# A change to a kernel

A Trainium2 kernel in Tile for eight cores. Each change is traced through the code before it is run; then its result is given, and at the end why.

## The inputs

From the reference program:

~~~python
kernel_name = 'mk_early_fusion_d1_tok_img1024_r4_64d3b9'
~~~

The reference program's inputs, by name, type and shape, before any split over the cores:

~~~text
x: bfloat16 [8, 512, 256, 4]
txt: bfloat16 [8, 77, 256]
L0_tok_weight: bfloat16 [256, 4]
L0_tok_weighted_sum: bfloat16 [256, 256]
L0_attn_in_proj_weight: bfloat16 [768, 256]
L0_attn_in_proj_bias: bfloat16 [768]
L0_attn_logit_scale: bfloat16 [16, 1, 1]
L0_attn_head_scale: bfloat16 [16, 1, 1]
L0_attn_out_w: bfloat16 [256, 256]
L0_attn_out_b: bfloat16 [256]
L0_ffn_gamma1: bfloat16 [256]
L0_ffn_Wq: bfloat16 [256, 256]
L0_ffn_bq: bfloat16 [256]
L0_ffn_Wdown: bfloat16 [256, 64]
L0_ffn_bdown: bfloat16 [64]
L0_ffn_Wup: bfloat16 [64, 512]
L0_ffn_bup: bfloat16 [512]
L0_ffn_Wo: bfloat16 [256, 256]
L0_ffn_bo: bfloat16 [256]
L0_ffn_gamma2: bfloat16 [256]
L0_ffn_Wg: bfloat16 [256, 8]
L0_ffn_bg: bfloat16 [8]
L0_ffn_We: bfloat16 [8, 256, 256]
~~~

## The kernel

This version passes the check below.

~~~python
import math
import numpy as np
import ml_dtypes
import concourse.bass as bass
import concourse.tile as tile
from concourse import mybir
F32 = mybir.dt.float32
BF16 = mybir.dt.bfloat16
AF = mybir.ActivationFunctionType
OP = mybir.AluOpType
AX = mybir.AxisListType
NEG = -1.0e30
NT = 5
SKEW = 3
GROUPS = [list(range(8))]
def input_shard_spec():
    return {"x": (None, ("core_a", "core_b", "hbm"), None, None)}
def _const_table():
    t = np.zeros((128, 128 + 128 + 64), np.float32)
    t[:, 0:128] = np.eye(128)
    t[:, 128:256] = 1.0
    p = np.arange(128)
    n4 = (p % 32) // 8
    par = (p % 32) // 16
    for c in range(4):
        t[:, 256 + c] = (n4 == c) * 1.0
        t[:, 272 + c] = np.where(n4 == c, 0.0, NEG)
    for c in range(2):
        t[:, 288 + c] = (par == c) * 1.0
        t[:, 304 + c] = np.where(par == c, 0.0, NEG)
    return t.astype(ml_dtypes.bfloat16)
def kernel(tc, ins, outs):
    nc = tc.nc
    out = outs[0]
    x = ins["x"]
    txt = ins["txt"]
    from contextlib import ExitStack
    with ExitStack() as st:
        cp = st.enter_context(tc.tile_pool(name="consts", bufs=1))
        wk = st.enter_context(tc.tile_pool(name="work", bufs=3))
        dp = st.enter_context(tc.tile_pool(name="dram", bufs=5, space=bass.MemoryType.DRAM))
        pt = st.enter_context(tc.tile_pool(name="ptr", bufs=2, space=bass.MemoryType.PSUM))
        pm = st.enter_context(tc.tile_pool(name="pmm", bufs=3, space=bass.MemoryType.PSUM))
        ps = st.enter_context(tc.tile_pool(name="psc", bufs=2, space=bass.MemoryType.PSUM))
        pa = st.enter_context(tc.tile_pool(name="pav", bufs=1, space=bass.MemoryType.PSUM))
        def ct(shape, dt, name):
            return cp.tile(shape, dt, name=name)
        def wt(shape, dt, name, bufs=None):
            return wk.tile(shape, dt, name=name, tag=name)
        def psum_t():
            return pt.tile([128, 1024], BF16, name="trp", tag="trp")
        def psum_m():
            return pm.tile([128, 512], F32, name="mmp", tag="mmp")
        nc.scalar.preload_act_table_set("natural_log_exp_and_others")
        pid = nc.sync.partition_id()
        cst = ct([128, 320], BF16, "cst")
        ctab = nc.inline_tensor(_const_table(), name="ctab")
        nc.sync.dma_start(cst[:], ctab[:])
        ident = cst[:, 0:128]
        ones = cst[:, 128:256]
        ht = [ct([128, 256], BF16, "htxt")]
        nc.gpsimd.memset(ht[0][:], 0.0)
        start = nc.s_assert_within(pid * 10 - (pid // 7) * 3, 0, 67)
        nc.sync.dma_start(ht[0][0:80, :], txt[:, bass.ds(start, 10), :].rearrange("b n f -> n b f"))
        win_raw = ct([128, 6, 256], BF16, "win_raw")
        nc.sync.dma_start(win_raw[:], ins["L0_attn_in_proj_weight"][:, :].rearrange("(c p) f -> p c f", p=128))
        xs = []
        for tt in range(4):
            xt = ct([128, 1024], BF16, f"x{tt}")
            for n in range(16):
                pass
            nc.sync.dma_start(
                xt[:],
                x[:, tt * 16:(tt + 1) * 16, :, :].rearrange("b n i d -> n b (i d)"),
            )
            xs.append(xt)
        ws_raw = ct([128, 2, 256], BF16, "ws_raw")
        nc.sync.dma_start(ws_raw[:], ins["L0_tok_weighted_sum"][:, :].rearrange("(c p) i -> p c i", p=128))
        tw_raw = ct([128, 2, 4], BF16, "tw_raw")
        nc.sync.dma_start(tw_raw[:], ins["L0_tok_weight"][:, :].rearrange("(c p) d -> p c d", p=128))
        wout_raw = ct([128, 2, 256], BF16, "wout_raw")
        nc.sync.dma_start(wout_raw[:], ins["L0_attn_out_w"][:, :].rearrange("(c p) f -> p c f", p=128))
        w2 = ct([128, 2, 768], BF16, "w2")
        nc.sync.dma_start(w2[:, :, 0:256], ins["L0_ffn_Wq"][:, :].rearrange("(c p) f -> p c f", p=128))
        wdown_raw = ct([128, 2, 64], BF16, "wdown_raw")
        nc.sync.dma_start(wdown_raw[:], ins["L0_ffn_Wdown"][:, :].rearrange("(c p) f -> p c f", p=128))
        wup = ct([64, 512], BF16, "wup")
        nc.sync.dma_start(wup[:], ins["L0_ffn_Wup"][:, :])
        wo = ct([128, 2, 256], BF16, "wo")
        nc.sync.dma_start(wo[:], ins["L0_ffn_Wo"][:, :].rearrange("(c p) f -> p c f", p=128))
        wg = ct([128, 2, 8], BF16, "wg")
        nc.sync.dma_start(wg[:], ins["L0_ffn_Wg"][:, :].rearrange("(c p) e -> p c e", p=128))
        we = ct([128, 8, 2, 256], BF16, "we")
        nc.sync.dma_start(we[:], ins["L0_ffn_We"][:, :, :].rearrange("e (c p) f -> p e c f", p=128))
        brow = ct([128, 2056], BF16, "brow")
        nc.gpsimd.memset(brow[:], 0.0)
        def rowload(dst, name, n):
            nc.gpsimd.dma_start(dst, ins[name][:].rearrange("(a f) -> a f", a=1))
        rowload(brow[0:1, 0:768], "L0_attn_in_proj_bias", 768)
        rowload(brow[0:1, 768:1024], "L0_attn_out_b", 256)
        rowload(brow[0:1, 1024:1280], "L0_ffn_bq", 256)
        rowload(brow[0:1, 1792:2048], "L0_ffn_bo", 256)
        rowload(brow[0:1, 2048:2056], "L0_ffn_bg", 8)
        bup = ct([1, 512], BF16, "bup")
        rowload(bup[:], "L0_ffn_bup", 512)
        bdown = ct([64, 1], BF16, "bdown")
        nc.gpsimd.dma_start(bdown[:], ins["L0_ffn_bdown"][:].rearrange("(p a) -> p a", a=1))
        gam_raw = ct([128, 4], BF16, "gam_raw")
        nc.gpsimd.dma_start(gam_raw[:, 0:2], ins["L0_ffn_gamma1"][:].rearrange("(c p) -> p c", p=128))
        nc.gpsimd.dma_start(gam_raw[:, 2:4], ins["L0_ffn_gamma2"][:].rearrange("(c p) -> p c", p=128))
        hs_raw = ct([1, 32], BF16, "hs_raw")
        nc.gpsimd.dma_start(hs_raw[:, 0:16], ins["L0_attn_head_scale"][:, :, :].rearrange("h a b -> (a b) h"))
        nc.gpsimd.dma_start(hs_raw[:, 16:32], ins["L0_attn_logit_scale"][:, :, :].rearrange("h a b -> (a b) h"))
        gam = ct([128, 4], F32, "gam")
        nc.vector.tensor_copy(gam[:], gam_raw[:])
        kc = ct([128, 4], F32, "kc")
        nc.vector.memset(kc[:, 0:1], 1e-5)
        nc.vector.memset(kc[:, 1:2], 1e-11)
        nc.vector.memset(kc[:, 2:3], 1e-6)
        hb = psum_m()
        nc.tensor.matmul(hb[:, 0:32], lhsT=ones[0:1, :], rhs=hs_raw[0:1, :], start=True, stop=True)
        lsadd = ct([128, 32], F32, "lsadd")
        LN17 = 0.5 * 17.0 * math.log(2.0)
        nc.vector.tensor_scalar(lsadd[:, 0:16], hb[:, 16:32], math.log(1.0 / 0.01), LN17, OP.min, OP.add)
        nc.vector.memset(lsadd[:, 16:32], LN17)
        hsb = ct([128, 16], F32, "hsb")
        nc.vector.tensor_copy(hsb[:], hb[:, 0:16])
        winT = ct([128, 2, 768], BF16, "winT")
        for kk in range(2):
            tp = psum_t()
            for r in range(6):
                nc.tensor.transpose(tp[:, r * 128:(r + 1) * 128], win_raw[:, r, kk * 128:(kk + 1) * 128], ident)
            if kk == 0:
                nc.scalar.copy(winT[:, kk, :], tp[:, 0:768])
            else:
                nc.vector.tensor_copy(winT[:, kk, :], tp[:, 0:768])
        tw = ct([128, 2, 4], F32, "tw")
        nc.vector.tensor_copy(tw[:], tw_raw[:])
        diag = ct([128, 2, 4, 128], BF16, "diag")
        for oc in range(2):
            for d in range(4):
                nc.vector.tensor_scalar(diag[:, oc, d, :], ident, tw[:, oc, d:d + 1], None, OP.mult)
        wtok = ct([128, 2, 4, 256], BF16, "wtok")
        for ih in range(2):
            for oc in range(2):
                mp = psum_m()
                nc.tensor.matmul(mp[:], lhsT=ws_raw[:, oc, ih * 128:(ih + 1) * 128],
                                 rhs=diag[:, oc].rearrange("p d o -> p (d o)"), start=True, stop=True)
                dst = wtok[:, ih, :, oc * 128:(oc + 1) * 128]
                src = mp[:].rearrange("p (d o) -> p d o", d=4)
                if oc == 0:
                    nc.scalar.copy(dst, src)
                else:
                    nc.vector.tensor_copy(dst, src)
        woutT = ct([128, 2, 256], BF16, "woutT")
        tp = psum_t()
        for kk in range(2):
            for r in range(2):
                nc.tensor.transpose(tp[:, kk * 256 + r * 128:kk * 256 + (r + 1) * 128],
                                    wout_raw[:, r, kk * 128:(kk + 1) * 128], ident)
        nc.scalar.copy(woutT[:].rearrange("p c f -> p (c f)"), tp[:, 0:512])
        tp = psum_t()
        wdT = ct([64, 256], BF16, "wdT")
        for kk in range(2):
            nc.tensor.transpose(tp[0:64, kk * 128:(kk + 1) * 128], wdown_raw[:, kk, :], ident)
        nc.vector.tensor_copy(wdT[:], tp[0:64, 0:256])
        for kk in range(2):
            mp = psum_m()
            nc.tensor.matmul(mp[:], lhsT=wdT[:, kk * 128:(kk + 1) * 128], rhs=wup[:], start=True, stop=True)
            v4 = mp[:].rearrange("p (h t d) -> p t h d", t=2, d=16)
            nc.scalar.copy(w2[:, kk, 256:768].rearrange("p (t h d) -> p t h d", t=2, d=16), v4)
        mp = psum_m()
        nc.tensor.matmul(mp[0:1, :], lhsT=bdown[:], rhs=wup[:], start=True, stop=False)
        nc.tensor.matmul(mp[0:1, :], lhsT=ones[0:1, 0:1], rhs=bup[:], start=False, stop=True)
        nc.scalar.copy(brow[0:1, 1280:1792].rearrange("p (t h d) -> p t h d", t=2, d=16),
                       mp[0:1, :].rearrange("p (h t d) -> p t h d", t=2, d=16))
        NB = 3
        qkp1, qkp2, vp1, vb2 = [], [], [], []
        for b in range(NB):
            t1 = ct([128, 32, 32], BF16, f"qkp1_{b}")
            nc.gpsimd.tensor_copy(t1[:, 0:16, 16:32], cst[:, 256:272].unsqueeze(1).to_broadcast([128, 16, 16]))
            nc.gpsimd.tensor_copy(t1[:, 16:32, 16:32], cst[:, 272:288].unsqueeze(1).to_broadcast([128, 16, 16]))
            qkp1.append(t1)
            t2 = ct([128, 32, 32], BF16, f"qkp2_{b}")
            nc.gpsimd.tensor_copy(t2[:, 0:16, 16:32], cst[:, 288:304].unsqueeze(1).to_broadcast([128, 16, 16]))
            nc.gpsimd.tensor_copy(t2[:, 16:32, 16:32], cst[:, 304:320].unsqueeze(1).to_broadcast([128, 16, 16]))
            qkp2.append(t2)
            t3 = ct([128, 16, 18], BF16, f"vp1_{b}")
            nc.gpsimd.memset(t3[:], 1.0)
            vp1.append(t3)
            t4 = ct([128, 16, 18], BF16, f"vb2_{b}")
            nc.gpsimd.memset(t4[:], 1.0)
            vb2.append(t4)
        def transpose256(src, dst, scale=None):
            tp = psum_t()
            for kk in range(2):
                nc.tensor.transpose(tp[:, kk * 128:(kk + 1) * 128], src[:, kk * 128:(kk + 1) * 128], ident)
            if scale is None:
                nc.scalar.copy(dst[:].rearrange("p c t -> p (c t)"), tp[:, 0:256])
            else:
                for kk in range(2):
                    nc.scalar.activation(dst[:, kk, :], tp[:, kk * 128:(kk + 1) * 128], AF.Copy,
                                         scale=scale[:, kk:kk + 1])
        def softmax_av(S, Vt, scale, name):
            mx = wt([128, 16], F32, name + "mx")
            S3 = S[:].rearrange("p (a m) -> p a m", a=16)
            nc.vector.reduce_max(mx[:], S3, axis=AX.X)
            sm = wt([128, 16, 32], F32, name + "sm")
            nc.vector.tensor_tensor(sm[:], S3, mx[:].unsqueeze(2).to_broadcast([128, 16, 32]), OP.subtract)
            p = wt([128, 16, 32], BF16, name + "p")
            nc.scalar.activation(p[:], sm[:], AF.Exp, scale=scale)
            pT = wt([128, 16, 32], BF16, name + "pT")
            nc.vector.transpose(pT[:].rearrange("p a m -> p (a m)"), p[:].rearrange("p a m -> p (a m)"))
            av = pa.tile([128, 512], F32, name="avp", tag="avp")
            av3 = av[:, 0:16 * 20].rearrange("p (a d) -> p a d", d=20)
            for a in range(16):
                for j in range(4):
                    sl = slice(32 * j, 32 * j + 32)
                    nc.tensor.matmul(av3[sl, a, 0:17], lhsT=pT[sl, a, :], rhs=Vt[sl, a, 0:17],
                                     start=True, stop=True)
            rec = wt([128, 16], F32, name + "rec")
            nc.vector.reciprocal(rec[:], av3[:, :, 16])
            o = wt([128, 16, 16], BF16, name + "o")
            nc.vector.tensor_tensor(o[:], av3[:, :, 0:16], rec[:].unsqueeze(2).to_broadcast([128, 16, 16]), OP.mult)
            return o
        def proj(lhs, rhs, bias, mp, lo, n):
            o = mp[:, lo:lo + n]
            nc.tensor.matmul(o, lhsT=ones, rhs=bias, start=True, stop=False)
            for kk in range(2):
                nc.tensor.matmul(o, lhsT=lhs[:, kk, :], rhs=rhs(kk), start=False, stop=kk == 1)
        def rstd_act(dst, var, bias, scale):
            nc.scalar.activation(dst, var, AF.Ln, bias=bias, scale=scale)
            nc.scalar.activation(dst, dst, AF.Exp, scale=-0.5)
        def run(t):
            b = t % NB
            if t == 0:
                hsb_t = ht[0]
                h = wt([128, 256], F32, "h")
                nc.vector.tensor_copy(h[:], ht[0][:])
                hin = h
            else:
                xr = xs[t - 1][:].rearrange("p (i d) -> p d i", d=4)
                tp = psum_t()
                xT = wt([128, 8, 128], BF16, "xT")
                for ih in range(2):
                    for d in range(4):
                        c = ih * 4 + d
                        nc.tensor.transpose(tp[:, c * 128:(c + 1) * 128], xr[:, d, ih * 128:(ih + 1) * 128], ident)
                nc.scalar.copy(xT[:, 0:4, :].rearrange("p c t -> p (c t)"), tp[:, 0:512])
                nc.vector.tensor_copy(xT[:, 4:8, :].rearrange("p c t -> p (c t)"), tp[:, 512:1024])
                hp = psum_m()
                for c in range(8):
                    nc.tensor.matmul(hp[:, 0:256], lhsT=xT[:, c, :], rhs=wtok[:, c // 4, c % 4, :],
                                     start=c == 0, stop=c == 7)
                h = wt([128, 256], F32, "h")
                nc.scalar.copy(h[:], hp[:, 0:256])
            yield
            bs = wt([128, 6], F32, "bs1")
            nc.vector.bn_stats(bs[:], h[:])
            mv = wt([128, 2], F32, "mv1")
            nc.vector.bn_aggr(mv[:], bs[:])
            rs = wt([128, 1], F32, "rs1")
            rstd_act(rs[:], mv[:, 1:2], kc[:, 0:1], 1.0)
            xn = wt([128, 256], BF16, "xn1")
            nc.vector.tensor_scalar(xn[:], h[:], mv[:, 0:1], rs[:], OP.subtract, OP.mult)
            xnT = wt([128, 2, 128], BF16, "xnT1")
            transpose256(xn, xnT)
            yield
            qk = psum_m()
            proj(xnT, lambda kk: winT[:, kk, 0:512], brow[:, 0:512], qk, 0, 512)
            vv = psum_m()
            proj(xnT, lambda kk: winT[:, kk, 512:768], brow[:, 512:768], vv, 0, 256)
            nc.vector.tensor_tensor(vp1[b][:, :, 0:16], vv[:, 0:256].rearrange("p (h d) -> p h d", d=16),
                                    hsb[:].unsqueeze(2).to_broadcast([128, 16, 16]), OP.mult)
            yield
            sq = wt([128, 32, 16], F32, "sq")
            nc.scalar.activation(sq[:].rearrange("p h d -> p (h d)"), qk[:], AF.Square)
            ssq = wt([128, 32], F32, "ssq")
            nc.vector.reduce_sum(ssq[:], sq[:], axis=AX.X)
            nc.vector.tensor_scalar(ssq[:], ssq[:], 1e-24, None, OP.max)
            lnq = wt([128, 32], F32, "lnq")
            nc.scalar.activation(lnq[:], ssq[:], AF.Ln, scale=float(2 ** 17))
            nc.vector.scalar_tensor_tensor(lnq[:], lnq[:], -0.5, lsadd[:], OP.mult, OP.add)
            rn = wt([128, 32], F32, "rn")
            nc.scalar.activation(rn[:], lnq[:], AF.Exp)
            nc.vector.tensor_tensor(qkp1[b][:, :, 0:16], qk[:].rearrange("p (h d) -> p h d", d=16),
                                    rn[:].unsqueeze(2).to_broadcast([128, 32, 16]), OP.mult)
            qkT = wt([128, 32, 32], BF16, "qkT1")
            nc.vector.transpose(qkT[:].rearrange("p h t -> p (h t)"), qkp1[b][:].rearrange("p h c -> p (h c)"))
            yield
            S = ps.tile([128, 512], F32, name="sp", tag="sp")
            for hh in range(16):
                for j in range(4):
                    sl = slice(32 * j, 32 * j + 32)
                    nc.tensor.matmul(S[sl, hh * 32:(hh + 1) * 32], lhsT=qkT[sl, hh, :], rhs=qkT[sl, 16 + hh, :],
                                     start=True, stop=True)
            yield
            o1 = softmax_av(S, vp1[b], 1.0, "a1")
            yield
            oT = wt([128, 2, 128], BF16, "oT1")
            transpose256(o1[:].rearrange("p h d -> p (h d)"), oT)
            ap = psum_m()
            proj(oT, lambda kk: woutT[:, kk, :], brow[:, 768:1024], ap, 0, 256)
            h2 = wt([128, 256], F32, "h2")
            nc.vector.tensor_tensor(h2[:], ap[:, 0:256], h[:], OP.add)
            yield
            bs2 = wt([128, 6], F32, "bs2")
            nc.vector.bn_stats(bs2[:], h2[:])
            mv2 = wt([128, 2], F32, "mv2")
            nc.vector.bn_aggr(mv2[:], bs2[:])
            r2 = wt([128, 2], F32, "r2")
            nc.scalar.activation(r2[:, 0:1], mv2[:, 1:2], AF.Ln, bias=kc[:, 0:1])
            nc.scalar.activation(r2[:, 1:2], mv2[:, 1:2], AF.Ln, bias=kc[:, 1:2], scale=1.0 + 1e-6)
            nc.scalar.activation(r2[:], r2[:], AF.Exp, scale=-0.5)
            xf = wt([128, 256], F32, "xf")
            nc.vector.tensor_scalar(xf[:], h2[:], mv2[:, 0:1], r2[:, 0:1], OP.subtract, OP.mult)
            h1 = wt([128, 256], BF16, "h1")
            nc.vector.tensor_scalar(h1[:], h2[:], mv2[:, 0:1], r2[:, 1:2], OP.subtract, OP.mult)
            yield
            h1T = wt([128, 2, 128], BF16, "h1T")
            transpose256(h1, h1T, gam[:, 0:2])
            qk2 = psum_m()
            proj(h1T, lambda kk: w2[:, kk, 0:512], brow[:, 1024:1536], qk2, 0, 512)
            v2 = psum_m()
            proj(h1T, lambda kk: w2[:, kk, 512:768], brow[:, 1536:1792], v2, 0, 256)
            nc.scalar.copy(qkp2[b][:, :, 0:16], qk2[:].rearrange("p (h d) -> p h d", d=16))
            v2s = wt([128, 256], BF16, "v2s")
            nc.scalar.copy(v2s[:], v2[:, 0:256])
            vd = dp.tile([16, 8, 256], BF16, name="vd", tag="vd")
            nc.sync.dma_start(vd[:].rearrange("i q f -> q i f"), v2s[:])
            nc.sync.dma_start(vb2[b][:, :, 0:16], vd[:].rearrange("i q (g d) -> (q g) i d", d=16))
            yield
            qkT2 = wt([128, 2, 16, 2, 16], BF16, "qkT2")
            for s_ in range(2):
                nc.vector.transpose(qkT2[:, s_].rearrange("p i t h -> p h t i"),
                                    qkp2[b][:, s_ * 16:(s_ + 1) * 16, :])
            S2 = ps.tile([128, 512], F32, name="sp", tag="sp")
            for i in range(16):
                for j in range(4):
                    sl = slice(32 * j, 32 * j + 32)
                    nc.tensor.matmul(S2[sl, i * 32:(i + 1) * 32], lhsT=qkT2[sl, 0, i].rearrange("p t h -> p (t h)"),
                                     rhs=qkT2[sl, 1, i].rearrange("p t h -> p (t h)"), start=True, stop=True)
            yield
            o2 = softmax_av(S2, vb2[b], 0.25, "a2")
            yield
            o2r = wt([128, 256], BF16, "o2r")
            od = dp.tile([16, 8, 256], BF16, name="od", tag="od")
            nc.sync.dma_start(od[:].rearrange("i q (g d) -> (q g) i d", d=16), o2[:])
            nc.sync.dma_start(o2r[:], od[:].rearrange("i q f -> q i f"))
            yield
            o2T = wt([128, 2, 128], BF16, "o2T")
            transpose256(o2r, o2T)
            wp = psum_m()
            proj(o2T, lambda kk: wo[:, kk, :], brow[:, 1792:2048], wp, 0, 256)
            x2 = wt([128, 256], F32, "x2")
            nc.vector.tensor_tensor(x2[:], wp[:, 0:256], xf[:], OP.add)
            yield
            sq2 = wt([128, 256], F32, "sq2")
            ss2 = wt([128, 1], F32, "ss2")
            nc.scalar.activation(sq2[:], x2[:], AF.Square, accum_out=ss2[:])
            r3 = wt([128, 1], F32, "r3")
            rstd_act(r3[:], ss2[:], kc[:, 2:3], 1.0 / 256.0)
            h3 = wt([128, 256], BF16, "h3")
            nc.vector.tensor_scalar(h3[:], x2[:], r3[:], None, OP.mult)
            yield
            h3T = wt([128, 2, 128], BF16, "h3T")
            transpose256(h3, h3T, gam[:, 2:4])
            gp = psum_m()
            proj(h3T, lambda kk: wg[:, kk, :], brow[:, 2048:2056], gp, 0, 8)
            gm = wt([128, 1], F32, "gm")
            nc.vector.reduce_max(gm[:], gp[:, 0:8], axis=AX.X, negate=True)
            ge = wt([128, 8], F32, "ge")
            gs = wt([128, 1], F32, "gs")
            nc.scalar.activation(ge[:], gp[:, 0:8], AF.Exp, bias=gm[:], accum_out=gs[:])
            gr = wt([128, 1], F32, "gr")
            nc.vector.reciprocal(gr[:], gs[:])
            gt = wt([128, 8], BF16, "gt")
            nc.vector.tensor_scalar(gt[:], ge[:], gr[:], None, OP.mult)
            yield
            gb = wt([128, 8, 128], BF16, "gb")
            for half in range(2):
                gbp = psum_m()
                for e4 in range(4):
                    e = half * 4 + e4
                    nc.tensor.matmul(gbp[:, e4 * 128:(e4 + 1) * 128], lhsT=gt[:, e:e + 1].to_broadcast([128, 128]),
                                     rhs=ident, start=True, stop=True)
                nc.scalar.copy(gb[:, half * 4:half * 4 + 4, :].rearrange("p e t -> p (e t)"), gbp[:])
            hg = wt([128, 2, 8, 128], BF16, "hg")
            for kk in range(2):
                nc.vector.tensor_tensor(hg[:, kk], gb[:], h3T[:, kk:kk + 1, :].to_broadcast([128, 8, 128]), OP.mult)
            base = wt([128, 256], F32, "base")
            nc.gpsimd.tensor_tensor(base[:], h2[:], x2[:], OP.add)
            yield
            mo = psum_m()
            for e in range(8):
                for kk in range(2):
                    nc.tensor.matmul(mo[:, 0:256], lhsT=hg[:, kk, e, :], rhs=we[:, e, kk, :],
                                     start=e == 0 and kk == 0, stop=e == 7 and kk == 1)
            res = wt([128, 256], BF16, "res")
            nc.vector.tensor_tensor(res[:], mo[:, 0:256], base[:], OP.add)
            yield
            every = ct([128, 8, 256], BF16, f"every{t}")
            with tc.collective(replica_groups=GROUPS, shared_outs=[every[:]], sems=1) as cc:
                (recv,) = cc.sems
                inc = cc.remote_dma_broadcast_einops(every[:], res[:], remote_sem=recv, repeat="R p f -> S p R f")
                cc.wait_inc(recv, inc, acquire=[every[:]])
            for r in range(8):
                if t > 0:
                    n0 = r * 64 + (t - 1) * 16
                    nc.sync.dma_start(out[:, n0:n0 + 16, :].rearrange("b n f -> n b f"), every[:, r, :])
                elif r < 7:
                    n0 = 512 + r * 10
                    nc.sync.dma_start(out[:, n0:n0 + 10, :].rearrange("b n f -> n b f"), every[0:80, r, :])
                else:
                    nc.sync.dma_start(out[:, 582:589, :].rearrange("b n f -> n b f"), every[24:80, r, :])
        gens = [run(t) for t in range(NT)]
        NS = 18
        order = sorted([(s_ + SKEW * t, t, s_) for t in range(NT) for s_ in range(NS)])
        for _, t, s_ in order:
            next(gens[t], None)
~~~

## The check

Each version is built for the chip and then run in the instruction-level simulator with its race detector on. The run must end, and the outputs must be finite and agree with the reference within bounds. A version can fail by a data race, a semaphore race, a deadlock, NaN or inf, wrong values, a read of memory that it has not written, or a refusal by the build. The simulator fills memory that was never written with NaN and refuses most reads of bytes that still belong to an earlier tile. Tile gives a tile its slot at its first write; tiles of one tag take their slots in the order in which the code first writes them, while other ready work may be reordered; a deadlock over slots is found when the kernel is built.

## Change 1, to the kernel above

~~~diff
--- before.py
+++ after.py
@@ -16,7 +16,7 @@
 def input_shard_spec():
     return {"x": (None, ("core_a", "core_b", "hbm"), None, None)}
 def _const_table():
-    t = np.zeros((128, 128 + 128 + 64), np.float32)
+    t = np.zeros((128, 128 + 128 + 64 + 256), np.float32)
     t[:, 0:128] = np.eye(128)
     t[:, 128:256] = 1.0
     p = np.arange(128)
@@ -28,6 +28,9 @@
     for c in range(2):
         t[:, 288 + c] = (par == c) * 1.0
         t[:, 304 + c] = np.where(par == c, 0.0, NEG)
+    for c in range(2):
+        for h in range(16):
+            t[h, 320 + c * 128:320 + (c + 1) * 128] = (h == c * 8 + p // 16) * 1.0
     return t.astype(ml_dtypes.bfloat16)
 def kernel(tc, ins, outs):
     nc = tc.nc
@@ -38,6 +41,7 @@
     with ExitStack() as st:
         cp = st.enter_context(tc.tile_pool(name="consts", bufs=1))
         wk = st.enter_context(tc.tile_pool(name="work", bufs=3))
+        ev = st.enter_context(tc.tile_pool(name="evd", bufs=1, space=bass.MemoryType.DRAM))
         dp = st.enter_context(tc.tile_pool(name="dram", bufs=5, space=bass.MemoryType.DRAM))
         pt = st.enter_context(tc.tile_pool(name="ptr", bufs=2, space=bass.MemoryType.PSUM))
         pm = st.enter_context(tc.tile_pool(name="pmm", bufs=3, space=bass.MemoryType.PSUM))
@@ -53,7 +57,7 @@
             return pm.tile([128, 512], F32, name="mmp", tag="mmp")
         nc.scalar.preload_act_table_set("natural_log_exp_and_others")
         pid = nc.sync.partition_id()
-        cst = ct([128, 320], BF16, "cst")
+        cst = ct([128, 576], BF16, "cst")
         ctab = nc.inline_tensor(_const_table(), name="ctab")
         nc.sync.dma_start(cst[:], ctab[:])
         ident = cst[:, 0:128]
@@ -62,69 +66,80 @@
         nc.gpsimd.memset(ht[0][:], 0.0)
         start = nc.s_assert_within(pid * 10 - (pid // 7) * 3, 0, 67)
         nc.sync.dma_start(ht[0][0:80, :], txt[:, bass.ds(start, 10), :].rearrange("b n f -> n b f"))
+        def rows128(name):
+            return ins[name][:, :].rearrange("(c p) f -> p c f", p=128)
+        def rowload(eng, dst, src):
+            eng.dma_start(dst, src.rearrange("(a f) -> a f", a=1))
+        def colload(eng, dst, src):
+            eng.dma_start(dst, src.rearrange("(c p) -> p c", p=128))
         win_raw = ct([128, 6, 256], BF16, "win_raw")
-        nc.sync.dma_start(win_raw[:], ins["L0_attn_in_proj_weight"][:, :].rearrange("(c p) f -> p c f", p=128))
+        ws_raw = ct([128, 2, 256], BF16, "ws_raw")
+        tw_raw = ct([128, 2, 4], BF16, "tw_raw")
+        wout_raw = ct([128, 2, 256], BF16, "wout_raw")
+        w2 = ct([128, 2, 768], BF16, "w2")
+        wdown_raw = ct([128, 2, 64], BF16, "wdown_raw")
+        wup_raw = ct([64, 512], BF16, "wup_raw")
+        wo = ct([128, 2, 256], BF16, "wo")
+        wg = ct([128, 2, 8], BF16, "wg")
+        we = ct([128, 8, 2, 256], BF16, "we")
+        brow = ct([128, 1032], BF16, "brow")
+        obrow = ct([1, 512], BF16, "obrow")
+        bvc = ct([128, 2], BF16, "bvc")
+        bup_raw = ct([1, 512], BF16, "bup_raw")
+        bdown = ct([64, 1], BF16, "bdown")
+        gam_raw = ct([128, 4], BF16, "gam_raw")
+        ls_raw = ct([1, 16], BF16, "ls_raw")
+        hs_col = ct([16, 1], BF16, "hs_col")
         xs = []
         for tt in range(4):
-            xt = ct([128, 1024], BF16, f"x{tt}")
-            for n in range(16):
-                pass
-            nc.sync.dma_start(
-                xt[:],
-                x[:, tt * 16:(tt + 1) * 16, :, :].rearrange("b n i d -> n b (i d)"),
-            )
-            xs.append(xt)
-        ws_raw = ct([128, 2, 256], BF16, "ws_raw")
-        nc.sync.dma_start(ws_raw[:], ins["L0_tok_weighted_sum"][:, :].rearrange("(c p) i -> p c i", p=128))
-        tw_raw = ct([128, 2, 4], BF16, "tw_raw")
-        nc.sync.dma_start(tw_raw[:], ins["L0_tok_weight"][:, :].rearrange("(c p) d -> p c d", p=128))
-        wout_raw = ct([128, 2, 256], BF16, "wout_raw")
-        nc.sync.dma_start(wout_raw[:], ins["L0_attn_out_w"][:, :].rearrange("(c p) f -> p c f", p=128))
-        w2 = ct([128, 2, 768], BF16, "w2")
-        nc.sync.dma_start(w2[:, :, 0:256], ins["L0_ffn_Wq"][:, :].rearrange("(c p) f -> p c f", p=128))
-        wdown_raw = ct([128, 2, 64], BF16, "wdown_raw")
-        nc.sync.dma_start(wdown_raw[:], ins["L0_ffn_Wdown"][:, :].rearrange("(c p) f -> p c f", p=128))
-        wup = ct([64, 512], BF16, "wup")
-        nc.sync.dma_start(wup[:], ins["L0_ffn_Wup"][:, :])
-        wo = ct([128, 2, 256], BF16, "wo")
-        nc.sync.dma_start(wo[:], ins["L0_ffn_Wo"][:, :].rearrange("(c p) f -> p c f", p=128))
-        wg = ct([128, 2, 8], BF16, "wg")
-        nc.sync.dma_start(wg[:], ins["L0_ffn_Wg"][:, :].rearrange("(c p) e -> p c e", p=128))
-        we = ct([128, 8, 2, 256], BF16, "we")
+            xs.append(ct([128, 1024], BF16, f"x{tt}"))
+        def xload(tt):
+            nc.sync.dma_start(xs[tt][:], x[:, tt * 16:(tt + 1) * 16, :, :].rearrange("b n i d -> n b (i d)"))
+        nc.gpsimd.memset(brow[:], 0.0)
+        nc.scalar.dma_start(win_raw[:], rows128("L0_attn_in_proj_weight"))
+        nc.scalar.dma_start(ws_raw[:], rows128("L0_tok_weighted_sum"))
+        nc.scalar.dma_start(tw_raw[:], rows128("L0_tok_weight"))
+        xload(0)
+        rowload(nc.gpsimd, brow[0:1, 0:512], ins["L0_attn_in_proj_bias"][0:512])
+        nc.gpsimd.dma_start(ls_raw[:], ins["L0_attn_logit_scale"][:, :, :].rearrange("h a b -> (a b) h"))
+        nc.gpsimd.dma_start(hs_col[:], ins["L0_attn_head_scale"][:, :, :].rearrange("h a b -> h (a b)"))
+        nc.sync.dma_start(wout_raw[:], rows128("L0_attn_out_w"))
+        xload(1)
+        rowload(nc.gpsimd, obrow[0:1, 0:256], ins["L0_attn_out_b"][:])
+        colload(nc.gpsimd, bvc[:], ins["L0_attn_in_proj_bias"][512:768])
+        nc.sync.dma_start(w2[:, :, 0:256], rows128("L0_ffn_Wq"))
+        nc.sync.dma_start(wdown_raw[:], rows128("L0_ffn_Wdown"))
+        nc.sync.dma_start(wup_raw[:], ins["L0_ffn_Wup"][:, :])
+        nc.gpsimd.dma_start(bdown[:], ins["L0_ffn_bdown"][:].rearrange("(p a) -> p a", a=1))
+        rowload(nc.gpsimd, bup_raw[:], ins["L0_ffn_bup"][:])
+        rowload(nc.gpsimd, brow[0:1, 512:768], ins["L0_ffn_bq"][:])
+        colload(nc.gpsimd, gam_raw[:, 0:2], ins["L0_ffn_gamma1"][:])
+        xload(2)
+        nc.sync.dma_start(wo[:], rows128("L0_ffn_Wo"))
+        xload(3)
+        nc.sync.dma_start(wg[:], rows128("L0_ffn_Wg"))
         nc.sync.dma_start(we[:], ins["L0_ffn_We"][:, :, :].rearrange("e (c p) f -> p e c f", p=128))
-        brow = ct([128, 2056], BF16, "brow")
-        nc.gpsimd.memset(brow[:], 0.0)
-        def rowload(dst, name, n):
-            nc.gpsimd.dma_start(dst, ins[name][:].rearrange("(a f) -> a f", a=1))
-        rowload(brow[0:1, 0:768], "L0_attn_in_proj_bias", 768)
-        rowload(brow[0:1, 768:1024], "L0_attn_out_b", 256)
-        rowload(brow[0:1, 1024:1280], "L0_ffn_bq", 256)
-        rowload(brow[0:1, 1792:2048], "L0_ffn_bo", 256)
-        rowload(brow[0:1, 2048:2056], "L0_ffn_bg", 8)
-        bup = ct([1, 512], BF16, "bup")
-        rowload(bup[:], "L0_ffn_bup", 512)
-        bdown = ct([64, 1], BF16, "bdown")
-        nc.gpsimd.dma_start(bdown[:], ins["L0_ffn_bdown"][:].rearrange("(p a) -> p a", a=1))
-        gam_raw = ct([128, 4], BF16, "gam_raw")
-        nc.gpsimd.dma_start(gam_raw[:, 0:2], ins["L0_ffn_gamma1"][:].rearrange("(c p) -> p c", p=128))
-        nc.gpsimd.dma_start(gam_raw[:, 2:4], ins["L0_ffn_gamma2"][:].rearrange("(c p) -> p c", p=128))
-        hs_raw = ct([1, 32], BF16, "hs_raw")
-        nc.gpsimd.dma_start(hs_raw[:, 0:16], ins["L0_attn_head_scale"][:, :, :].rearrange("h a b -> (a b) h"))
-        nc.gpsimd.dma_start(hs_raw[:, 16:32], ins["L0_attn_logit_scale"][:, :, :].rearrange("h a b -> (a b) h"))
+        colload(nc.gpsimd, gam_raw[:, 2:4], ins["L0_ffn_gamma2"][:])
+        rowload(nc.gpsimd, brow[0:1, 1024:1032], ins["L0_ffn_bg"][:])
+        rowload(nc.gpsimd, obrow[0:1, 256:512], ins["L0_ffn_bo"][:])
         gam = ct([128, 4], F32, "gam")
-        nc.vector.tensor_copy(gam[:], gam_raw[:])
         kc = ct([128, 4], F32, "kc")
         nc.vector.memset(kc[:, 0:1], 1e-5)
         nc.vector.memset(kc[:, 1:2], 1e-11)
         nc.vector.memset(kc[:, 2:3], 1e-6)
-        hb = psum_m()
-        nc.tensor.matmul(hb[:, 0:32], lhsT=ones[0:1, :], rhs=hs_raw[0:1, :], start=True, stop=True)
+        LN17 = 0.5 * 17.0 * math.log(2.0)
         lsadd = ct([128, 32], F32, "lsadd")
-        LN17 = 0.5 * 17.0 * math.log(2.0)
-        nc.vector.tensor_scalar(lsadd[:, 0:16], hb[:, 16:32], math.log(1.0 / 0.01), LN17, OP.min, OP.add)
-        nc.vector.memset(lsadd[:, 16:32], LN17)
-        hsb = ct([128, 16], F32, "hsb")
-        nc.vector.tensor_copy(hsb[:], hb[:, 0:16])
+        hsT = ct([128, 2], F32, "hsT")
+        def prep_ls():
+            hb = psum_m()
+            nc.tensor.matmul(hb[:, 0:16], lhsT=ones[0:1, :], rhs=ls_raw[0:1, :], start=True, stop=True)
+            nc.vector.tensor_scalar(lsadd[:, 0:16], hb[:, 0:16], math.log(1.0 / 0.01), LN17, OP.min, OP.add)
+            nc.gpsimd.memset(lsadd[:, 16:32], LN17)
+            hb = psum_m()
+            for c in range(2):
+                nc.tensor.matmul(hb[:, c:c + 1], lhsT=cst[0:16, 320 + c * 128:320 + (c + 1) * 128], rhs=hs_col[:],
+                                 start=True, stop=True)
+            nc.vector.tensor_copy(hsT[:], hb[:, 0:2])
         winT = ct([128, 2, 768], BF16, "winT")
         for kk in range(2):
             tp = psum_t()
@@ -134,46 +149,79 @@
                 nc.scalar.copy(winT[:, kk, :], tp[:, 0:768])
             else:
                 nc.vector.tensor_copy(winT[:, kk, :], tp[:, 0:768])
-        tw = ct([128, 2, 4], F32, "tw")
-        nc.vector.tensor_copy(tw[:], tw_raw[:])
-        diag = ct([128, 2, 4, 128], BF16, "diag")
-        for oc in range(2):
-            for d in range(4):
-                nc.vector.tensor_scalar(diag[:, oc, d, :], ident, tw[:, oc, d:d + 1], None, OP.mult)
         wtok = ct([128, 2, 4, 256], BF16, "wtok")
-        for ih in range(2):
+        def prep_tok():
+            tw = ct([128, 2, 4], F32, "tw")
+            nc.vector.tensor_copy(tw[:], tw_raw[:])
+            diag = ct([128, 2, 4, 128], BF16, "diag")
             for oc in range(2):
+                for d in range(4):
+                    nc.vector.tensor_scalar(diag[:, oc, d, :], ident, tw[:, oc, d:d + 1], None, OP.mult)
+            for ih in range(2):
+                for oc in range(2):
+                    mp = psum_m()
+                    nc.tensor.matmul(mp[:], lhsT=ws_raw[:, oc, ih * 128:(ih + 1) * 128],
+                                     rhs=diag[:, oc].rearrange("p d o -> p (d o)"), start=True, stop=True)
+                    dst = wtok[:, ih, :, oc * 128:(oc + 1) * 128]
+                    src = mp[:].rearrange("p (d o) -> p d o", d=4)
+                    if oc == 0:
+                        nc.scalar.copy(dst, src)
+                    else:
+                        nc.vector.tensor_copy(dst, src)
+        woutT = ct([128, 2, 256], BF16, "woutT")
+        obb = ct([128, 256], F32, "obb")
+        def prep_out():
+            tp = psum_t()
+            for kk in range(2):
+                for r in range(2):
+                    nc.tensor.transpose(tp[:, kk * 256 + r * 128:kk * 256 + (r + 1) * 128],
+                                        wout_raw[:, r, kk * 128:(kk + 1) * 128], ident)
+            for kk in range(2):
+                nc.scalar.activation(woutT[:, kk, :], tp[:, kk * 256:(kk + 1) * 256], AF.Copy, scale=hsT[:, kk:kk + 1])
+            mp = psum_m()
+            for kk in range(2):
+                nc.tensor.matmul(mp[:, 0:256], lhsT=bvc[:, kk:kk + 1].to_broadcast([128, 128]), rhs=woutT[:, kk, :],
+                                 start=kk == 0, stop=False)
+            nc.tensor.matmul(mp[:, 0:256], lhsT=ones[0:1, :], rhs=obrow[0:1, 0:256], start=False, stop=True)
+            nc.scalar.copy(obb[:], mp[:, 0:256])
+        wup = ct([64, 2, 16, 16], BF16, "wup")
+        bup = ct([1, 2, 16, 16], BF16, "bup")
+        wup2 = wup[:].rearrange("p t h d -> p (t h d)")
+        bup2 = bup[:].rearrange("p t h d -> p (t h d)")
+        bob = ct([128, 256], F32, "bob")
+        def prep_kv():
+            nc.gpsimd.tensor_copy(wup[:], wup_raw[:].rearrange("p (h t d) -> p t h d", t=2, d=16))
+            nc.gpsimd.tensor_copy(bup[:], bup_raw[:].rearrange("p (h t d) -> p t h d", t=2, d=16))
+            nc.gpsimd.tensor_copy(gam[:, 0:2], gam_raw[:, 0:2])
+            tp = psum_t()
+            wdT = ct([64, 256], BF16, "wdT")
+            for kk in range(2):
+                nc.tensor.transpose(tp[0:64, kk * 128:(kk + 1) * 128], wdown_raw[:, kk, :], ident)
+            nc.scalar.copy(wdT[:], tp[0:64, 0:256])
+            for kk in range(2):
                 mp = psum_m()
-                nc.tensor.matmul(mp[:], lhsT=ws_raw[:, oc, ih * 128:(ih + 1) * 128],
-                                 rhs=diag[:, oc].rearrange("p d o -> p (d o)"), start=True, stop=True)
-                dst = wtok[:, ih, :, oc * 128:(oc + 1) * 128]
-                src = mp[:].rearrange("p (d o) -> p d o", d=4)
-                if oc == 0:
-                    nc.scalar.copy(dst, src)
-                else:
-                    nc.vector.tensor_copy(dst, src)
-        woutT = ct([128, 2, 256], BF16, "woutT")
-        tp = psum_t()
-        for kk in range(2):
-            for r in range(2):
-                nc.tensor.transpose(tp[:, kk * 256 + r * 128:kk * 256 + (r + 1) * 128],
-                                    wout_raw[:, r, kk * 128:(kk + 1) * 128], ident)
-        nc.scalar.copy(woutT[:].rearrange("p c f -> p (c f)"), tp[:, 0:512])
-        tp = psum_t()
-        wdT = ct([64, 256], BF16, "wdT")
-        for kk in range(2):
-            nc.tensor.transpose(tp[0:64, kk * 128:(kk + 1) * 128], wdown_raw[:, kk, :], ident)
-        nc.vector.tensor_copy(wdT[:], tp[0:64, 0:256])
-        for kk in range(2):
+                nc.tensor.matmul(mp[:], lhsT=wdT[:, kk * 128:(kk + 1) * 128], rhs=wup2, start=True, stop=True)
+                nc.scalar.copy(w2[:, kk, 256:768], mp[:])
             mp = psum_m()
-            nc.tensor.matmul(mp[:], lhsT=wdT[:, kk * 128:(kk + 1) * 128], rhs=wup[:], start=True, stop=True)
-            v4 = mp[:].rearrange("p (h t d) -> p t h d", t=2, d=16)
-            nc.scalar.copy(w2[:, kk, 256:768].rearrange("p (t h d) -> p t h d", t=2, d=16), v4)
-        mp = psum_m()
-        nc.tensor.matmul(mp[0:1, :], lhsT=bdown[:], rhs=wup[:], start=True, stop=False)
-        nc.tensor.matmul(mp[0:1, :], lhsT=ones[0:1, 0:1], rhs=bup[:], start=False, stop=True)
-        nc.scalar.copy(brow[0:1, 1280:1792].rearrange("p (t h d) -> p t h d", t=2, d=16),
-                       mp[0:1, :].rearrange("p (h t d) -> p t h d", t=2, d=16))
+            nc.tensor.matmul(mp[0:1, 0:256], lhsT=bdown[:], rhs=wup2[:, 0:256], start=True, stop=False)
+            nc.tensor.matmul(mp[0:1, 0:256], lhsT=ones[0:1, 0:1], rhs=bup2[:, 0:256], start=False, stop=True)
+            nc.scalar.copy(brow[0:1, 768:1024], mp[0:1, 0:256])
+        def prep_bo():
+            mp = psum_m()
+            for kk in range(2):
+                nc.tensor.matmul(mp[:, kk:kk + 1], lhsT=wup2[:, 256 + kk * 128:256 + (kk + 1) * 128], rhs=bdown[:],
+                                 start=True, stop=False)
+                nc.tensor.matmul(mp[:, kk:kk + 1], lhsT=bup2[:, 256 + kk * 128:256 + (kk + 1) * 128],
+                                 rhs=ones[0:1, 0:1], start=False, stop=True)
+            bv2c = ct([128, 2], BF16, "bv2c")
+            nc.scalar.copy(bv2c[:], mp[:, 0:2])
+            mp = psum_m()
+            for kk in range(2):
+                nc.tensor.matmul(mp[:, 0:256], lhsT=bv2c[:, kk:kk + 1].to_broadcast([128, 128]), rhs=wo[:, kk, :],
+                                 start=kk == 0, stop=False)
+            nc.tensor.matmul(mp[:, 0:256], lhsT=ones[0:1, :], rhs=obrow[0:1, 256:512], start=False, stop=True)
+            nc.scalar.copy(bob[:], mp[:, 0:256])
+            nc.gpsimd.tensor_copy(gam[:, 2:4], gam_raw[:, 2:4])
         NB = 3
         qkp1, qkp2, vp1, vb2 = [], [], [], []
         for b in range(NB):
@@ -225,9 +273,10 @@
             return o
         def proj(lhs, rhs, bias, mp, lo, n):
             o = mp[:, lo:lo + n]
-            nc.tensor.matmul(o, lhsT=ones, rhs=bias, start=True, stop=False)
-            for kk in range(2):
-                nc.tensor.matmul(o, lhsT=lhs[:, kk, :], rhs=rhs(kk), start=False, stop=kk == 1)
+            if bias is not None:
+                nc.tensor.matmul(o, lhsT=ones, rhs=bias, start=True, stop=False)
+            for kk in range(2):
+                nc.tensor.matmul(o, lhsT=lhs[:, kk, :], rhs=rhs(kk), start=bias is None and kk == 0, stop=kk == 1)
         def rstd_act(dst, var, bias, scale):
             nc.scalar.activation(dst, var, AF.Ln, bias=bias, scale=scale)
             nc.scalar.activation(dst, dst, AF.Exp, scale=-0.5)
@@ -269,9 +318,10 @@
             qk = psum_m()
             proj(xnT, lambda kk: winT[:, kk, 0:512], brow[:, 0:512], qk, 0, 512)
             vv = psum_m()
-            proj(xnT, lambda kk: winT[:, kk, 512:768], brow[:, 512:768], vv, 0, 256)
-            nc.vector.tensor_tensor(vp1[b][:, :, 0:16], vv[:, 0:256].rearrange("p (h d) -> p h d", d=16),
-                                    hsb[:].unsqueeze(2).to_broadcast([128, 16, 16]), OP.mult)
+            proj(xnT, lambda kk: winT[:, kk, 512:768], None, vv, 0, 256)
+            nc.scalar.copy(vp1[b][:, :, 0:16], vv[:, 0:256].rearrange("p (h d) -> p h d", d=16))
+            hob = wt([128, 256], F32, "hob")
+            nc.gpsimd.tensor_tensor(hob[:], h[:], obb[:], OP.add)
             yield
             sq = wt([128, 32, 16], F32, "sq")
             nc.scalar.activation(sq[:].rearrange("p h d -> p (h d)"), qk[:], AF.Square)
@@ -300,9 +350,9 @@
             oT = wt([128, 2, 128], BF16, "oT1")
             transpose256(o1[:].rearrange("p h d -> p (h d)"), oT)
             ap = psum_m()
-            proj(oT, lambda kk: woutT[:, kk, :], brow[:, 768:1024], ap, 0, 256)
+            proj(oT, lambda kk: woutT[:, kk, :], None, ap, 0, 256)
             h2 = wt([128, 256], F32, "h2")
-            nc.vector.tensor_tensor(h2[:], ap[:, 0:256], h[:], OP.add)
+            nc.vector.tensor_tensor(h2[:], ap[:, 0:256], hob[:], OP.add)
             yield
             bs2 = wt([128, 6], F32, "bs2")
             nc.vector.bn_stats(bs2[:], h2[:])
@@ -313,16 +363,17 @@
             nc.scalar.activation(r2[:, 1:2], mv2[:, 1:2], AF.Ln, bias=kc[:, 1:2], scale=1.0 + 1e-6)
             nc.scalar.activation(r2[:], r2[:], AF.Exp, scale=-0.5)
             xf = wt([128, 256], F32, "xf")
-            nc.vector.tensor_scalar(xf[:], h2[:], mv2[:, 0:1], r2[:, 0:1], OP.subtract, OP.mult)
+            nc.gpsimd.tensor_scalar(xf[:], h2[:], mv2[:, 0:1], r2[:, 0:1], OP.subtract, OP.mult)
+            nc.gpsimd.tensor_tensor(xf[:], xf[:], bob[:], OP.add)
             h1 = wt([128, 256], BF16, "h1")
             nc.vector.tensor_scalar(h1[:], h2[:], mv2[:, 0:1], r2[:, 1:2], OP.subtract, OP.mult)
             yield
             h1T = wt([128, 2, 128], BF16, "h1T")
             transpose256(h1, h1T, gam[:, 0:2])
             qk2 = psum_m()
-            proj(h1T, lambda kk: w2[:, kk, 0:512], brow[:, 1024:1536], qk2, 0, 512)
+            proj(h1T, lambda kk: w2[:, kk, 0:512], brow[:, 512:1024], qk2, 0, 512)
             v2 = psum_m()
-            proj(h1T, lambda kk: w2[:, kk, 512:768], brow[:, 1536:1792], v2, 0, 256)
+            proj(h1T, lambda kk: w2[:, kk, 512:768], None, v2, 0, 256)
             nc.scalar.copy(qkp2[b][:, :, 0:16], qk2[:].rearrange("p (h d) -> p h d", d=16))
             v2s = wt([128, 256], BF16, "v2s")
             nc.scalar.copy(v2s[:], v2[:, 0:256])
@@ -351,7 +402,7 @@
             o2T = wt([128, 2, 128], BF16, "o2T")
             transpose256(o2r, o2T)
             wp = psum_m()
-            proj(o2T, lambda kk: wo[:, kk, :], brow[:, 1792:2048], wp, 0, 256)
+            proj(o2T, lambda kk: wo[:, kk, :], None, wp, 0, 256)
             x2 = wt([128, 256], F32, "x2")
             nc.vector.tensor_tensor(x2[:], wp[:, 0:256], xf[:], OP.add)
             yield
@@ -366,7 +417,7 @@
             h3T = wt([128, 2, 128], BF16, "h3T")
             transpose256(h3, h3T, gam[:, 2:4])
             gp = psum_m()
-            proj(h3T, lambda kk: wg[:, kk, :], brow[:, 2048:2056], gp, 0, 8)
+            proj(h3T, lambda kk: wg[:, kk, :], brow[:, 1024:1032], gp, 0, 8)
             gm = wt([128, 1], F32, "gm")
             nc.vector.reduce_max(gm[:], gp[:, 0:8], axis=AX.X, negate=True)
             ge = wt([128, 8], F32, "ge")
@@ -387,34 +438,38 @@
                 nc.scalar.copy(gb[:, half * 4:half * 4 + 4, :].rearrange("p e t -> p (e t)"), gbp[:])
             hg = wt([128, 2, 8, 128], BF16, "hg")
             for kk in range(2):
-                nc.vector.tensor_tensor(hg[:, kk], gb[:], h3T[:, kk:kk + 1, :].to_broadcast([128, 8, 128]), OP.mult)
+                eng = (nc.vector, nc.gpsimd)[kk]
+                eng.tensor_tensor(hg[:, kk], gb[:], h3T[:, kk:kk + 1, :].to_broadcast([128, 8, 128]), OP.mult)
             base = wt([128, 256], F32, "base")
             nc.gpsimd.tensor_tensor(base[:], h2[:], x2[:], OP.add)
             yield
             mo = psum_m()
-            for e in range(8):
-                for kk in range(2):
+            for kk in range(2):
+                for e in range(8):
                     nc.tensor.matmul(mo[:, 0:256], lhsT=hg[:, kk, e, :], rhs=we[:, e, kk, :],
                                      start=e == 0 and kk == 0, stop=e == 7 and kk == 1)
             res = wt([128, 256], BF16, "res")
             nc.vector.tensor_tensor(res[:], mo[:, 0:256], base[:], OP.add)
             yield
-            every = ct([128, 8, 256], BF16, f"every{t}")
+            np_ = 16 if t > 0 else 10
+            every = ev.tile([8, 8, np_, 256], BF16, name=f"every{t}")
             with tc.collective(replica_groups=GROUPS, shared_outs=[every[:]], sems=1) as cc:
                 (recv,) = cc.sems
-                inc = cc.remote_dma_broadcast_einops(every[:], res[:], remote_sem=recv, repeat="R p f -> S p R f")
+                inc = cc.remote_dma_broadcast_einops(every[:], res[0:np_ * 8, :], remote_sem=recv,
+                                                     repeat="R (n b) f -> S b R n f", sizes={"b": 8})
                 cc.wait_inc(recv, inc, acquire=[every[:]])
-            for r in range(8):
-                if t > 0:
-                    n0 = r * 64 + (t - 1) * 16
-                    nc.sync.dma_start(out[:, n0:n0 + 16, :].rearrange("b n f -> n b f"), every[:, r, :])
-                elif r < 7:
-                    n0 = 512 + r * 10
-                    nc.sync.dma_start(out[:, n0:n0 + 10, :].rearrange("b n f -> n b f"), every[0:80, r, :])
-                else:
-                    nc.sync.dma_start(out[:, 582:589, :].rearrange("b n f -> n b f"), every[24:80, r, :])
+            if t > 0:
+                o4 = out[:, 0:512, :].rearrange("b (r m) f -> b r m f", r=8)[:, :, (t - 1) * 16:t * 16, :]
+                nc.sync.dma_start(o4.rearrange("b r m f -> b r (m f)"), every[:].rearrange("b r n f -> b r (n f)"))
+            else:
+                o4 = out[:, 512:582, :].rearrange("b (r m) f -> b r (m f)", r=7)
+                nc.sync.dma_start(o4, every[:, 0:7].rearrange("b r n f -> b r (n f)"))
+                nc.sync.dma_start(out[:, 582:589, :], every[:, 7, 3:10, :])
         gens = [run(t) for t in range(NT)]
+        preps = {(0, 0): [prep_ls], (0, 2): [prep_tok], (0, 5): [prep_out], (0, 7): [prep_kv], (0, 10): [prep_bo]}
         NS = 18
         order = sorted([(s_ + SKEW * t, t, s_) for t in range(NT) for s_ in range(NS)])
         for _, t, s_ in order:
+            for f in preps.get((t, s_), []):
+                f()
             next(gens[t], None)
~~~

### Trace

1. The diff, hunk by hunk.
   - `_const_table` grows from 320 to 576 columns; rows 0..15 of columns 320:576 hold a head selector, and `cst` follows.
   - A DRAM pool `ev` with bufs=1 is added.
   - Loads are reordered over the scalar, gpsimd and sync queues. `brow` shrinks to 1032 columns. New tiles are `obrow`, `bvc`, `bup_raw`, `wup_raw`, `ls_raw`, `hs_col`.
   - Weight preparation moves into `prep_ls`, `prep_tok`, `prep_out`, `prep_kv`, `prep_bo`. New tiles are `hsT`, `obb`, `bob`, `bv2c`.
   - `proj` accepts `bias=None`.
   - Segment bodies: `vp1` is a plain copy, `hob` is added, `h2` uses `hob`, `xf` moves to gpsimd and adds `bob`, and the `brow` offsets change.
   - `hg[:, 1]` goes to gpsimd, and the expert loop is kk outer.
   - `every` becomes a DRAM tile, the broadcast reads `res[0:np_ * 8, :]`, and the output uses one or two DMAs.
   - `preps` is called from the driver loop.

2. Selector and `hsT`. With c=1, p=40, `h == c * 8 + p // 16` gives row 10, the head of channel 168. The matmul has K=16 (`cst[0:16, ...]`, `hs_col` [16,1]), M=128, N=1, both operands starting at partition 0. Each output column is its own one-shot group with `start=True, stop=True`; a later start in that bank clears written-bits, not data, as the Trainium skill's PSUM page states, so column 0 survives. `hsT` is right.

3. Does moving the head scale and the V bias alter the values? Softmax weights sum to one, so the bias passes through attention unchanged, and the scale is per head, so it commutes. `woutT[:, kk, :]` is scaled per input channel by `hsT[:, kk:kk + 1]`, and `obb` is bv times the scaled `woutT` plus the output bias. Algebraically equal. The same holds for `bob`: bv2 times `wo` plus bo, added to `xf`, which enters `x2`.

4. Column maps. `brow` now holds 0:512 for Q,K; 512:768 bq; 768:1024 the K half from `prep_kv`; 1024:1032 bg. Readers take `brow[:, 0:512]`, `brow[:, 512:1024]`, `brow[:, 1024:1032]`. They agree. `wup` is permuted to t,h,d before the matmul, so `w2[:, kk, 256:768]` holds K then V, as before. Rows 1..127 of `brow` come from the memset, so the all-ones `lhsT` adds only row 0.

5. `proj` with no bias: kk=0 has start true, kk=1 has stop true. The group opens and closes properly.

6. Gpsimd operands: `hob` reads `h` and `obb`, `xf` reads `h2`, `mv2`, `r2`, `bob`, and `hg[:, 1]` reads `gb` and `h3T`. All are SBUF; the PSUM ban is not met.

7. Output: `every` is [8, 8, 16, 256] or [8, 8, 10, 256]. For t=0, rank 7 begins at token 67, so token 70 is its n=3, and `every[:, 7, 3:10, :]` goes to 582:589, seven tokens. Formerly partitions 24:80 are n=3..9, so it agrees. For t=4, m runs 48:64. Each `every{t}` has its own name, and the bufs=1 pool makes no reuse. Whether the einops helper accepts the split pattern into DRAM is not shown.

8. Order of the preparation. `order` sorts by s_ + 3t, then t. A prep listed at (0, s) is issued just before segment s of t=0. Segments, by counting yields: 0 h, 1 norm, 2 QKV, 3 Q/K scaling, 4 S, 5 softmax, 6 out projection, 7 second norm, 8 second QKV, 9 S2, 10 softmax, 11 the o2 shuffle, 12 `wo`, 13 the third norm, 14 the gate.
   - `lsadd`: written at (0,0), first read in segment 3. Closed.
   - `wtok`: written before key 2, first read by t=1 segment 0 at key 3. Closed.
   - `woutT`: written before (0,5), first read by a segment at (0,6). Closed.
   - `w2`, K bias, `gam[:, 0:2]`: written before (0,7), first read at (0,8). Closed.
   - `gam[:, 2:4]`: written before (0,10), first read at (0,14). Closed.

9. Who writes `obb` before its first read? The only writer is `nc.scalar.copy(obb[:], mp[:, 0:256])` in `prep_out`, issued before (0,5). The first reader is `nc.gpsimd.tensor_tensor(hob[:], h[:], obb[:], OP.add)`, which stands after the `vp1` copy and before the yield that ends segment 2. For t=0 that is key 2, three driver steps before the writer is traced. Could `hob` be meant for segment 6, where it is consumed? The line itself is in segment 2. For t=1, segment 2 has key 5, and (5,0,5) sorts ahead of (5,1,2), so t=1 and later are covered; only t=0 is exposed.

10. Can dependency tracking turn the read into a wait for the later write? Dependencies follow traced accesses: a read traced before any write has no producer, and the later write becomes a write-after-read against it. At that read `obb` has had no write, so no data and not even a slot of its own. The ordering cannot repair it.

11. The same question for `bob`: its writer is in `prep_bo`, issued before (0,10). `nc.gpsimd.tensor_tensor(xf[:], xf[:], bob[:], OP.add)` is in segment 7, so t=0 reads it at key 7, too early. For t=1 segment 7 has key 10 and follows (0,10). A second instance of the same fault, met later.

12. Remaining places: `hob` has three slots in the work pool and lives from segment 2 to 6; t=3 segment 2 at key 11 comes after t=0 segment 6 at key 6, so no circular wait. The kk-outer expert loop still has one start and one stop: first (kk 0, e 0), last (kk 1, e 7).

13. Weighing: the `obb` read for t=0 precedes its only write on every schedule, and `bob` repeats it. The form should be a read of never-written memory; a slotless read refused at build, or NaN carried by `hob` into `h2`, are less likely labels for the same event. The forecast is a failure by an unwritten read.

Verdict before the run: it reads memory that it has not written, or goes out of bounds (chance of passing: 3 in 100).

### Result

The version read memory that it had not written, or went out of bounds.

~~~text
concourse.bass_interp.WorkerFailure: Worker process crashed during simulation: 1 (exit code 1), 2 (exit code 1), 3 (exit code 1), 4 (exit code 1), 5 (exit code 1), 6 (exit code 1), 7 (exit code 1), 8 (exit code 1)
Worker 1 raised RuntimeError: Attempt to read data for sbuf tensor obb_222 (id: 37) accessed memory that's uninitialized
(The other workers' errors are in this exception's `raised`, and on stderr.)
~~~

## Trying a fix

Steps 9 and 11 found this fault: tensor `obb_222` is `obb`, read by `hob` at key 2 before `prep_out` at `(0, 5)`; `bob` repeats it at key 7. Both preparations must be traced before those readers. Moving them earlier keeps the change's arithmetic and mends both in one line.

~~~diff
--- before.py
+++ after.py
@@ -467,5 +467,5 @@
                 nc.sync.dma_start(out[:, 582:589, :], every[:, 7, 3:10, :])
         gens = [run(t) for t in range(NT)]
-        preps = {(0, 0): [prep_ls], (0, 2): [prep_tok], (0, 5): [prep_out], (0, 7): [prep_kv], (0, 10): [prep_bo]}
+        preps = {(0, 0): [prep_ls], (0, 2): [prep_tok, prep_out], (0, 7): [prep_kv, prep_bo]}
         NS = 18
         order = sorted([(s_ + SKEW * t, t, s_) for t in range(NT) for s_ in range(NS)])
~~~

`prep_out` now precedes segment 2 and follows `prep_ls`, which writes `hsT`; `prep_bo` follows `prep_kv`, which writes `wup` and `bup`, and precedes segment 7. Each preparation evacuates its PSUM tiles itself, so the three `mmp` slots should not deadlock. No space is added. The remaining risk is a fault the crash hid, chiefly the broadcast's split pattern from SBUF into the DRAM tile `every`. A pass is likely. Chance of passing: 85 in 100.

The patched version gave wrong values.

~~~text
AssertionError: relative error 2.444060e-01 > 2e-2
assert 0.24440602538565973 < 0.02
~~~

### A second try, on top of the first

The first try removed the unwritten reads; another fault that they hid now shows, relative error 0.244 against 2e-2. Step 3 extends the fold to `bob`, wrongly. In the second attention `vb2` puts head g of a token on partition `(q g)`, and `qkT2` pairs `(t h)` with `(t h)`; the parity mask keeps one token's 16 heads. Query head h thus gets the sum over g of p(h,g)·bv2[g,d], which depends on the weights. `bob` instead supplies bv2[h,d] times `wo`; the change set this off by passing `None` for `v2`. In the first attention the weights run over tokens within one head, so `obb` is sound. The repair must add bv2 before mixing: the projection is the place, and `bob` keeps only the output bias.

~~~diff
--- before.py
+++ after.py
@@ -83,5 +83,5 @@
         wg = ct([128, 2, 8], BF16, "wg")
         we = ct([128, 8, 2, 256], BF16, "we")
-        brow = ct([128, 1032], BF16, "brow")
+        brow = ct([128, 1288], BF16, "brow")
         obrow = ct([1, 512], BF16, "obrow")
         bvc = ct([128, 2], BF16, "bvc")
@@ -204,21 +204,11 @@
                 nc.scalar.copy(w2[:, kk, 256:768], mp[:])
             mp = psum_m()
-            nc.tensor.matmul(mp[0:1, 0:256], lhsT=bdown[:], rhs=wup2[:, 0:256], start=True, stop=False)
-            nc.tensor.matmul(mp[0:1, 0:256], lhsT=ones[0:1, 0:1], rhs=bup2[:, 0:256], start=False, stop=True)
+            nc.tensor.matmul(mp[0:1, :], lhsT=bdown[:], rhs=wup2, start=True, stop=False)
+            nc.tensor.matmul(mp[0:1, :], lhsT=ones[0:1, 0:1], rhs=bup2, start=False, stop=True)
             nc.scalar.copy(brow[0:1, 768:1024], mp[0:1, 0:256])
+            nc.scalar.copy(brow[0:1, 1032:1288], mp[0:1, 256:512])
         def prep_bo():
             mp = psum_m()
-            for kk in range(2):
-                nc.tensor.matmul(mp[:, kk:kk + 1], lhsT=wup2[:, 256 + kk * 128:256 + (kk + 1) * 128], rhs=bdown[:],
-                                 start=True, stop=False)
-                nc.tensor.matmul(mp[:, kk:kk + 1], lhsT=bup2[:, 256 + kk * 128:256 + (kk + 1) * 128],
-                                 rhs=ones[0:1, 0:1], start=False, stop=True)
-            bv2c = ct([128, 2], BF16, "bv2c")
-            nc.scalar.copy(bv2c[:], mp[:, 0:2])
-            mp = psum_m()
-            for kk in range(2):
-                nc.tensor.matmul(mp[:, 0:256], lhsT=bv2c[:, kk:kk + 1].to_broadcast([128, 128]), rhs=wo[:, kk, :],
-                                 start=kk == 0, stop=False)
-            nc.tensor.matmul(mp[:, 0:256], lhsT=ones[0:1, :], rhs=obrow[0:1, 256:512], start=False, stop=True)
+            nc.tensor.matmul(mp[:, 0:256], lhsT=ones[0:1, :], rhs=obrow[0:1, 256:512], start=True, stop=True)
             nc.scalar.copy(bob[:], mp[:, 0:256])
             nc.gpsimd.tensor_copy(gam[:, 2:4], gam_raw[:, 2:4])
@@ -374,5 +364,5 @@
             proj(h1T, lambda kk: w2[:, kk, 0:512], brow[:, 512:1024], qk2, 0, 512)
             v2 = psum_m()
-            proj(h1T, lambda kk: w2[:, kk, 512:768], None, v2, 0, 256)
+            proj(h1T, lambda kk: w2[:, kk, 512:768], brow[:, 1032:1288], v2, 0, 256)
             nc.scalar.copy(qkp2[b][:, :, 0:16], qk2[:].rearrange("p (h d) -> p h d", d=16))
             v2s = wt([128, 256], BF16, "v2s")
~~~

The V bias again enters each head before the softmax mixes heads, and `bob` adds only the output bias, so `x2` equals the original apart from rounding. The 512 columns of the bias matmul fill exactly one PSUM bank. `brow` grows by 256 columns, still narrower than the original 2056, and its memset covers the new columns. The run reached the comparison, so the broadcast builds and ends; a second wrong value remains possible but unlikely. Chance of passing: 93 in 100.

The patched version passed the check.

The last run confirms that both faults are gone: this cures them (not run on a chip). The first patch's run had already ended the unwritten reads; the second patch's edits were tested only together. Together the two patches give up the second V-bias fold: the bias matmul for `v2` is back, and `prep_out` and `prep_bo` run earlier than the change meant. The `obb` fold and the change's other parts stay. The code shows no other place to mend.

## Why change 1 failed

Two rules decide the case. The first is about order: Tile draws its dependencies from the accesses to a tile in the order in which the code issues them, so a write issued later cannot feed an earlier read. The original kernel had no such buffer: `h` was added directly, and the biases came from `brow`, prepared before any generator ran.

The second is about algebra. A bias passes through a softmax average unchanged only if it is the same for everything that the weights run over. That holds over the tokens of one head, but not over a token's 16 heads, each with its own 16 bias values. There `bv2` must be added to V before the average. The original did so in the bias matmul of `v2`.

A chip would likely be harmed by both (not run): t=0 would add whatever bytes `obb` and `bob` then held, and the folded bias is wrong arithmetic on any machine.

The trace in hindsight. The forecast was right about the first failure. Step 9 decided it. One count there is false: "three driver steps before the writer is traced". It is three keys but five driver iterations, since (3, 1, 0) and (4, 1, 1) also run between (2, 0, 2) and the call before (5, 0, 5). The finding does not depend on it. The result settles step 13's doubt about the label: the kernel was built, and the simulator stopped at the read itself. Step 11's `bob` finding holds by the code, but no run reached that read.

Step 3 is false where it says "The same holds for `bob`": the second attention averages over heads. Wrong values appeared once the reads were in order, and the patched version, with the bias back in the projection, passed. Step 7 left the einops helper's acceptance open; the build accepted the call, and the patched version passed with it unchanged.

To carry over. When setup code is deferred into a staged driver, set each buffer's writer key against the earliest key of every reader, for the first tile above all. An operation placed early must still come after the setup step that writes its operand. Before folding a bias through an attention, check which axis the weights run over: the fold is valid only if the bias is constant along that axis.
